# Second-layer row lookup on TensorE narrowed to the D features, with the attention score of found rows recomputed on VectorE

A Trainium2 kernel in raw Bass, reviewed for correctness before it was run.

## The reference

~~~python
import numpy as np
import jax
import jax.numpy as jnp
def _softmax(x, axis=-1):
    return jax.nn.softmax(x, axis=axis)
def _gelu(x):
    return jax.nn.gelu(x, approximate=True)
def _silu(x):
    return jax.nn.silu(x)
def _sigmoid(x):
    return jax.nn.sigmoid(x)
def _layernorm(x, axis=-1, eps=1e-05):
    m = jnp.mean(x, axis=axis, keepdims=True)
    v = jnp.var(x, axis=axis, keepdims=True)
    return (x - m) / jnp.sqrt(v + eps)
def _scatter_add(tgt, idx, src, axis=0):
    return tgt.at[idx].add(src)
def _segment_sum(src, seg, n):
    return jax.ops.segment_sum(src, seg, n)
kernel_name = 'mk_gnn_resnorm_d2_gnn_r8_e407fa'
def setup_inputs(seed: int=0):
    np.random.seed(seed)
    _w = jnp.asarray
    def _rec_inputs():
        import jax
        import jax.numpy as jnp
        _gk = jax.random.key(seed)
        x = -0.000929 + 1 * jax.random.normal(jax.random.fold_in(_gk, 1), (12500, 32), jnp.float32)
        src = jax.random.randint(jax.random.fold_in(_gk, 2), (400000,), 0, 12500, jnp.int32)
        dst = jax.random.randint(jax.random.fold_in(_gk, 3), (400000,), 0, 12500, jnp.int32)
        _o = jnp.argsort(dst, stable=True)
        src = src[_o]
        dst = dst[_o]
        edge_attr_4 = 0.00086875 + 0.999764 * jax.random.normal(jax.random.fold_in(_gk, 12), (400000, 4), jnp.float32)
        edge_attr_8 = jax.random.uniform(jax.random.fold_in(_gk, 13), (400000, 8), jnp.float32, 0.0, 1)
        return (x, src, dst, edge_attr_4, edge_attr_8)
    x, src, dst, edge_attr_4, edge_attr_8 = _rec_inputs()
    def _L0_gnn_setup():
        import jax, jax.numpy as jnp
        import numpy as np
        N = 4096
        E = 65536
        MUL = 8
        NB = 8
        HR = 64
        NTP = 4 * MUL * MUL
        AVG_NEI = 16.0
        INV_SQRT3 = 1.0 / np.sqrt(3.0)
        ALPHA = 1.0 / np.sqrt(2.0 * MUL)
        key = jax.random.key(seed)
        ks = jax.random.split(key, 12)
        h = jax.random.normal(ks[0], (N, 4 * MUL), jnp.float32)
        edge_index = jax.random.randint(ks[1], (2, E), 0, N)
        edge_sh = jax.random.normal(ks[2], (E, 4), jnp.float32)
        edge_radial = jax.random.uniform(ks[3], (E, NB), jnp.float32)
        def lin(k, fi, fo):
            return (jax.random.normal(k, (fi, fo), jnp.float32) / np.sqrt(fi)).astype(jnp.float32)
        W1 = lin(ks[4], NB, HR)
        b1 = jnp.zeros((HR,), jnp.float32)
        W2 = lin(ks[5], HR, HR)
        b2 = jnp.zeros((HR,), jnp.float32)
        W3 = lin(ks[6], HR, NTP)
        b3 = jnp.zeros((NTP,), jnp.float32)
        Ws = jax.random.normal(ks[7], (MUL, MUL), jnp.float32)
        Wv = jax.random.normal(ks[8], (MUL, MUL), jnp.float32)
        return dict(h=h, edge_index=edge_index, edge_sh=edge_sh, edge_radial=edge_radial, n_atoms=N, W1=W1, b1=b1, W2=W2, b2=b2, W3=W3, b3=b3, Ws=Ws, Wv=Wv)
    _L0_gnn_all = _L0_gnn_setup()
    _L0_gnn_in = {k: v for k, v in _L0_gnn_all.items() if k in ('W1', 'b1', 'W2', 'b2', 'W3', 'b3', 'Ws', 'Wv')}
    del _L0_gnn_all
    def _L1_gnn_setup():
        import jax, jax.numpy as jnp
        import numpy as np
        N_NODES = 12500
        N_EDGES = 200000
        DIM1 = 32
        LEAKY_SLOPE = 0.01
        key = jax.random.key(seed)
        k1, k2, k3, k4 = jax.random.split(key, 4)
        h = jax.random.normal(k1, (N_NODES, DIM1), dtype=jnp.float32)
        attn_w = jax.random.normal(k2, (2 * DIM1,), dtype=jnp.float32) * (1.0 / np.sqrt(2 * DIM1))
        src = jax.random.randint(k3, (N_EDGES,), 0, N_NODES, dtype=jnp.int32)
        dst = jax.random.randint(k4, (N_EDGES,), 0, N_NODES, dtype=jnp.int32)
        return {'h': h, 'attn_w': attn_w, 'src': src, 'dst': dst}
    _L1_gnn_all = _L1_gnn_setup()
    _L1_gnn_in = {k: v for k, v in _L1_gnn_all.items() if k in ('attn_w',)}
    del _L1_gnn_all
    return {'x': x, 'src': src, 'dst': dst, 'edge_attr_4': edge_attr_4, 'edge_attr_8': edge_attr_8, 'L0_gnn_W1': _L0_gnn_in['W1'], 'L0_gnn_b1': _L0_gnn_in['b1'], 'L0_gnn_W2': _L0_gnn_in['W2'], 'L0_gnn_b2': _L0_gnn_in['b2'], 'L0_gnn_W3': _L0_gnn_in['W3'], 'L0_gnn_b3': _L0_gnn_in['b3'], 'L0_gnn_Ws': _L0_gnn_in['Ws'], 'L0_gnn_Wv': _L0_gnn_in['Wv'], 'L1_gnn_attn_w': _L1_gnn_in['attn_w']}
def reference(x, src, dst, edge_attr_4, edge_attr_8, L0_gnn_W1, L0_gnn_b1, L0_gnn_W2, L0_gnn_b2, L0_gnn_W3, L0_gnn_b3, L0_gnn_Ws, L0_gnn_Wv, L1_gnn_attn_w):
    import jax
    import jax.numpy as jnp
    def _L0_gnn_ref(h, edge_index, edge_sh, edge_radial, n_atoms, W1, b1, W2, b2, W3, b3, Ws, Wv):
        import jax, jax.numpy as jnp
        import numpy as np
        N = 4096
        E = 65536
        MUL = 8
        NB = 8
        HR = 64
        NTP = 4 * MUL * MUL
        AVG_NEI = 16.0
        INV_SQRT3 = 1.0 / np.sqrt(3.0)
        ALPHA = 1.0 / np.sqrt(2.0 * MUL)
        src, dst = (edge_index[0], edge_index[1])
        x = jax.nn.silu(edge_radial @ W1 + b1)
        x = jax.nn.silu(x @ W2 + b2)
        tpw = x @ W3 + b3
        P = MUL * MUL
        W00 = tpw[:, 0 * P:1 * P].reshape(-1, MUL, MUL)
        W110 = tpw[:, 1 * P:2 * P].reshape(-1, MUL, MUL)
        W01 = tpw[:, 2 * P:3 * P].reshape(-1, MUL, MUL)
        W10 = tpw[:, 3 * P:4 * P].reshape(-1, MUL, MUL)
        hs = h[:, :MUL]
        hv = h[:, MUL:].reshape(-1, MUL, 3)
        hs_e = hs[src]
        hv_e = hv[src]
        sh0 = edge_sh[:, 0]
        sh1 = edge_sh[:, 1:4]
        m0 = ALPHA * (jnp.einsum('eu,euw->ew', hs_e * sh0[:, None], W00) + INV_SQRT3 * jnp.einsum('eui,ei,euw->ew', hv_e, sh1, W110))
        m1 = ALPHA * (jnp.einsum('eu,ei,euw->ewi', hs_e, sh1, W01) + jnp.einsum('eui,euw->ewi', hv_e * sh0[:, None, None], W10))
        messages = jnp.concatenate([m0, m1.reshape(-1, 3 * MUL)], axis=-1)
        agg = jax.ops.segment_sum(messages, dst, num_segments=n_atoms) / np.sqrt(AVG_NEI)
        self0 = hs @ Ws / np.sqrt(MUL)
        self1 = jnp.einsum('nui,uw->nwi', hv, Wv) / np.sqrt(MUL)
        h_self = jnp.concatenate([self0, self1.reshape(-1, 3 * MUL)], axis=-1)
        return h_self + agg
    def _L1_gnn_ref(h, attn_w, src, dst):
        import jax, jax.numpy as jnp
        import numpy as np
        N_NODES = 12500
        N_EDGES = 200000
        DIM1 = 32
        LEAKY_SLOPE = 0.01
        N, d = h.shape
        s_src = h @ attn_w[:d]
        s_dst = h @ attn_w[d:]
        e = s_src[src] + s_dst[dst]
        e = jnp.where(e >= 0, e, LEAKY_SLOPE * e)
        m = jax.ops.segment_max(e, dst, num_segments=N)
        ex = jnp.exp(e - m[dst])
        denom = jax.ops.segment_sum(ex, dst, num_segments=N)
        alpha = ex / denom[dst]
        out = jax.ops.segment_sum(h[src] * alpha[:, None], dst, num_segments=N)
        return out
    edge_index = jnp.stack([src, dst])
    x = _layernorm(x + _L0_gnn_ref(x, edge_index, edge_attr_4, edge_attr_8, 12500, L0_gnn_W1, L0_gnn_b1, L0_gnn_W2, L0_gnn_b2, L0_gnn_W3, L0_gnn_b3, L0_gnn_Ws, L0_gnn_Wv), axis=-1)
    x = _layernorm(x + _L1_gnn_ref(x, L1_gnn_attn_w, src, dst), axis=-1)
    return x
_drawn_inputs = setup_inputs
def setup_inputs(seed=0):
    import zlib
    import numpy as np
    out = dict(_drawn_inputs(seed))
    spreads = {'L0_gnn_b1': (0.0, 0.268), 'L0_gnn_b2': (0.0, 0.1), 'L0_gnn_b3': (0.0, 0.1)}
    factors = {}
    for name, (base, spread) in spreads.items():
        noise = np.random.default_rng([zlib.crc32(name.encode()), seed]).standard_normal(out[name].shape)
        drawn = base * np.exp(spread * noise) if base else spread * noise
        out[name] = jnp.asarray(drawn.astype(out[name].dtype))
    for name, factor in factors.items():
        out[name] = (out[name] * factor).astype(out[name].dtype)
    return out
~~~

## The kernel before

This version passed the check below.

Parts that the change does not touch are left out, as marked.

~~~python
from contextlib import ExitStack
import concourse.bass as bass
from concourse import mybir
ALU = mybir.AluOpType
ACT = mybir.ActivationFunctionType
AX = mybir.AxisListType.X
F32 = mybir.dt.float32
I32 = mybir.dt.int32
BF16 = mybir.dt.bfloat16
F32R = mybir.dt.float32r
P = 128
N, D = 12500, 32
E = 400000
T = E // P
MUL, NB, HR = 8, 8, 64
NTP = 4 * MUL * MUL
GT = 6
GC = GT * P
HC = GC // 2
SLOTS = 4
HALF = SLOTS // 2
ITERS = T // (GT * SLOTS)
CT = SLOTS * GT
PIECE = 8
LAST = ITERS * SLOTS
HALFWAY = ITERS // 4
LAST_T = ITERS * CT
REST = T - LAST_T
XW = 3 * MUL + 3 * MUL
NC = 6
assert 0 < REST <= GT and ITERS % 2 == 0 and SLOTS % 2 == 0 and D // PIECE == SLOTS
NJ = 98
NPAD = P * NJ
LASTJ = N - (P - 1) * NJ
FIRSTS = 800
ROW = E // FIRSTS
SEARCHES = 101
assert 0 < LASTJ <= NJ and NJ + 2 <= SEARCHES < ITERS and SEARCHES % 2 == 1
TW = D + 1
SW = D + 2
BT = 25
BLOCKS = T // BT
PAIRS = BLOCKS // 2
assert BLOCKS == 2 * PAIRS + 1
NBATCH = 7
BJ = NJ // NBATCH
SJ = 512 // D
PT = 8
PA = GT * MUL * 3 * MUL
GT1 = BT - PT
PC = PT * P
BC = BJ * TW
CHUNKS = ((0, (PT + 1) // 2), ((PT + 1) // 2, PT))
SPLITS = 2
ROUND = 12582912.0
assert PT == 8 and NBATCH * BJ == NJ and BC <= 512 and BC % 2 == 0
TPAD = (ITERS + 1) * SLOTS * GT
SPAD = max(TPAD, (BLOCKS + 1) * BT)
assert NPAD <= 4 * TPAD
ABSENT = 1 << 20
rows_end = 2 * SLOTS * HC + SLOTS * GT * XW
SHC = 4 * CT
FIRST_FOUND = 2
BX = BJ * D
XROWS = 67
XPC = HALF * P
HALF_TILES = HALF * GT
assert XROWS * 2 >= ITERS + 3 and BX % 2 == 0 and BX <= 512 and FIRST_FOUND == 2
BLOCK_STEPS = 6
PART = 6
PACE, LAG = 4, 2
BIG = 1.0e30
EPS = 1e-5
def build(nc, x, x_wide, x_t, src, src_pe, src_rows, src_pex, src_rowsx, dst, dst_firsts, dst_edges, sh, radial_t, w1, b1, w2, b2, w3, b3, w_self,
          attn, base, nodes, out):
    dst_v = dst.rearrange("(p t) -> p t", p=P)
    dst_rows = dst.rearrange("(r c) -> r c", c=ROW)
    scan0 = nc.dram_tensor("scan0", (E, D), F32, kind="Internal").ap()
    scan1 = nc.dram_tensor("scan1", (E, SW), F32, kind="Internal").ap()
    table = nc.dram_tensor("table", (NPAD, TW), F32, kind="Internal").ap()
    qrows = nc.dram_tensor("qrows", (BLOCKS + 2, PC), F32, kind="Internal").ap()
    qx = nc.dram_tensor("qx", (1, XROWS * 2 * XPC), F32, kind="Internal").ap()
    qx_rows = qx.rearrange("o (r c) -> (o r) c", r=XROWS)
    starts = nc.dram_tensor("starts", (E, 1), F32, kind="Internal").ap()
# ... lines 85 to 90 left out
    with ExitStack() as ctx:
        def sb(name, shape, dt=F32):
            return ctx.enter_context(nc.sbuf_tensor(name, shape, dt))
        def pb(name, shape):
            return ctx.enter_context(nc.psum_tensor(name, shape, F32))
        def sem(name):
            return ctx.enter_context(nc.semaphore(name))
# ... lines 98 to 102 left out
        wselfs = sb("wselfs", [D, D])
        attns = sb("attns", [P, 2 * D])
        bases = sb("bases", [P, 1 + BJ + 2 * NBATCH + 1])
        iota = bases[:, 1:1 + BJ]
# ... lines 107 to 110 left out
        with ExitStack() as fetch:
            def sb0(name, shape, dt=F32):
                return fetch.enter_context(nc.sbuf_tensor(name, shape, dt))
# ... lines 114 to 121 left out
            with ExitStack() as staged:
                x_stage = staged.enter_context(nc.sbuf_tensor("x_stage", [P, NJ * D], F32))
# ... lines 124 to 133 left out
        qb = [big[:, 3 * T + i * PC:3 * T + (i + 1) * PC] for i in range(2)]
        assert 3 * T + 2 * PC <= TPAD * 4
        dstf = sb("dstf", [P, T])
        keep = sb("keep", [P, T])
        msgs_f = sb("msgs", [P, 120 * D])
        sums_f = sb("sums", [P, 120 * D])
        prod_f = sb("prod", [P, 2 * 2 * PA])
        prod_a = [prod_f[:, 2 * i * PA:(2 * i + 1) * PA] for i in range(2)]
        prod_b = [prod_f[:, (2 * i + 1) * PA:(2 * i + 2) * PA] for i in range(2)]
        idx = sb("idx", [P, 2, CT], I32)
        def msgs(m, tiles):
# ... lines 145 to 148 left out
        v = [v_f[:, i * BJ * D:(i + 1) * BJ * D].rearrange("p (j d) -> p j d", d=D) for i in range(3)]
        amod = sb("amod", [P, BLOCKS * PT])
        rounded = prod_f[:, 0:BLOCKS * PT]
        src_pe_i = prod_f[:, BLOCKS * PT:2 * BLOCKS * PT]
        rows_at = 2 * BLOCKS * PT
        row_i32, row_q = (prod_f[0:BLOCKS + 2, rows_at + i * PC:rows_at + (i + 1) * PC] for i in range(2))
        rounded_row = row_i32
        assert rows_at + 2 * PC <= 4 * PA
        AX_COLS = XROWS * 2 * HALF
        roundedx = prod_f[:, 0:AX_COLS]
        src_pex_i = prod_f[:, AX_COLS:2 * AX_COLS]
        rowx_i32, roundedx_row = (prod_f[0:XROWS, 2 * AX_COLS + i * 2 * XPC:2 * AX_COLS + (i + 1) * 2 * XPC]
                                  for i in range(2))
        rowx_q = prod_f[0:XROWS, 3 * PA:3 * PA + 2 * XPC]
        assert 2 * AX_COLS + 4 * XPC <= 3 * PA
        mask = sb("mask", [P, 2, PT, BJ])
        enter = sb("enter", [P, ITERS + 1])
        nodes_s = sb("nodes_s", [P, SEARCHES + 1])
# ... lines 167 to 183 left out
        chainpen_r = sb("chainpen_r", [TW, P])
        fcount = sb("fcount", [P, 1])
        first_i = sb("first_i", [P, 1], I32)
        cr = [sb(f"cr{i}", [TW, P]) for i in range(6)]
        carry = sb("carry", [P, 2, TW])
        ends = sb("ends", [P, 2, TW])
        edge_row = sb("edge_row", [P, SW])
        edge_new = sb("edge_new", [P, SW])
        pm = sb("pm", [P, 4])
        agg0 = msgs_f[:, 0:NJ * D].rearrange("p (j w) -> p j w", j=NJ)
        agg1 = msgs_f[:, 0:NJ * SW].rearrange("p (j w) -> p j w", j=NJ)
        spare = msgs_f[:, 0:T]
        h1 = sums_f[:, 0:NJ * TW].rearrange("p (j w) -> p j w", j=NJ)
        tval = sb("tval", [P, NJ])
        q = [sb(f"q{i}", [P, BJ]) for i in range(6)]
        idx1 = sb("idx1", [P, 2, BT], I32)
        ring = prod_f[:, 0:2 * BT * TW].rearrange("p (k t w) -> p k t w", k=2, w=TW)
        score = sb("score", [P, 2, BT])
        diff = sb("diff", [P, 2, BT])
        got_f = [msgs_f[:, i * TW * BT:(i + 1) * TW * BT] for i in range(2)]
        got = [a.rearrange("p (f t) -> p f t", t=BT) for a in got_f]
        decay_f = msgs_f[:, 2 * TW * BT:3 * TW * BT]
        decay = decay_f.rearrange("p (f t) -> p f t", t=BT)
        enter1 = sb("enter1", [P, 1])
        run_at, run_size = 2 * BT * TW, 2 * (BT + 1) * SW
        run = prod_f[:, run_at:run_at + run_size].rearrange("p (k t w) -> p k t w", k=2, w=SW)
        picked_at = run_at + run_size
        picked = [prod_f[:, picked_at + i * BC:picked_at + (i + 1) * BC].rearrange("p (w a) -> p w a", a=BJ)
                  for i in range(2)]
        with ExitStack() as first:
            def sb1(name, shape, dt=F32):
                return first.enter_context(nc.sbuf_tensor(name, shape, dt))
            xs_f = sb1("xs", [P, max(NJ * TW, FIRSTS)])
            early = sb1("early", [P, rows_end + NC * MUL * CT + FIRSTS // 2])
            hid1 = sb1("hid1", [P, HC])
            hv = sb1("hv", [P, 2, HALF * GT, 3 * MUL])
            bprod = sb1("bprod", [P, HALF * GT, 3, MUL])
            red_0 = sb1("red", [P, NC, MUL, CT])
            tmp = sb1("tmp", [P, 3, MUL, CT])
            keep8 = sb1("keep8", [P, 2, PIECE * CT])
            junk_row = sb1("junk_row", [P, ROW])
            dst_row = sb1("dst_row", [P, ROW], I32)
        with ExitStack() as second:
            def sb2(name, shape, dt=F32):
                return second.enter_context(nc.sbuf_tensor(name, shape, dt))
            lows = sb2("lows", [P, NJ * TW], F32R)
            highs = sb2("highs", [P, NJ * TW], F32R)
            hot_f = sb2("hot", [P, NBATCH * PC], F32R)
        xs = xs_f[:, NJ * (TW - D):NJ * TW].rearrange("p (j d) -> p j d", d=D)
        assert all((b + 1) * BC <= NJ * (TW - D) + (b + 1) * BJ * D for b in range(NBATCH))
        result = xs_f[:, 0:NJ * D].rearrange("p (j d) -> p j d", d=D)
        firsts = xs_f[:, 0:FIRSTS].bitcast(I32)
        rad = early[0:2 * NB, 0:SLOTS * HC].rearrange("p (k c) -> p k c", k=SLOTS)
        hid2 = early[:, SLOTS * HC:2 * SLOTS * HC].rearrange("p (b c) -> p b c", b=2)
        rows = early[:, 2 * SLOTS * HC:rows_end].rearrange("p (k t c) -> p k t c", k=SLOTS, t=GT)
        early_red = early[:, rows_end:rows_end + NC * MUL * CT].rearrange("p (c w t) -> p c w t", c=NC, w=MUL)
        red = [red_0, early_red]
        junk = early[:, rows_end + NC * MUL * CT:].bitcast(BF16)
        def split(s, g):
            return (highs, lows)[s][:, g * BC:(g + 1) * BC]
        def hot(c):
            first_tile, end_tile = CHUNKS[c]
            return hot_f[:, NBATCH * P * first_tile:NBATCH * P * end_tile].rearrange("p (g e) -> p g e", g=NBATCH)
        hid = pb("hid", [P, 2, 512])
        tpw = [pb(f"tpw{i}", [P, 3 * 512]) for i in range(2)]
        def tpw_v(b):
            return tpw[b][:, 0:GT * NTP].rearrange("p (t c) -> p t c", t=GT)
        acc_f = fill[:, 0:TW * BT]
        acc = acc_f.rearrange("p (f t) -> p f t", t=BT)
        def bank(i):
            return tpw[i // 3][:, (i % 3) * 512:(i % 3 + 1) * 512]
        found = [bank(i) for i in range(6)] + [hid[:, i, :] for i in range(2)]
        weights_in, w3_in, dst_in, x_in = sem("weights_in"), sem("w3_in"), sem("dst_in"), sem("x_in")
        base_in, sh_in = sem("base_in"), sem("sh_in")
        edges_in, firsts_in = sem("edges_in"), sem("firsts_in")
        cleared, w3_scaled, starts_zeroed = sem("cleared"), sem("w3_scaled"), sem("starts_zeroed")
# ... lines 260 to 265 left out
        layer2_done, hid2_ready = sem("layer2_done"), sem("hid2_ready")
        x_edges_in, qx_ready, qx_out, qx_in = sem("x_edges_in"), sem("qx_ready"), sem("qx_out"), [sem(f"qx_in{i}") for i in range(2)]
        x_stage_in, x_split_ready = sem("x_stage_in"), sem("x_split_ready")
        nearx_ready, hotx_ready = sem("nearx_ready"), sem("hotx_ready")
        foundx_ready, foundx_used, maskx_ready, x_picked = sem("foundx_ready"), sem("foundx_used"), sem("maskx_ready"), sem("x_picked")
        tpw_ready, tpw_used = sem("tpw_ready"), sem("tpw_used")
        hv_ready, bprod_ready, b_ready = sem("hv_ready"), sem("bprod_ready"), sem("b_ready")
        red_ready, scaled, msgs_ready = sem("red_ready"), sem("scaled"), sem("msgs_ready")
        sums_ready, sums_stored = sem("sums_ready"), [sem(f"sums_stored{i}") for i in range(2)]
        entered = sem("entered")
        keep_ready, keep8_ready, scanned = sem("keep_ready"), sem("keep8_ready"), sem("scanned")
        firsts_counted, row_ready, dst_row_in = sem("firsts_counted"), sem("row_ready"), sem("dst_row_in")
        row_counted = sem("row_counted")
        vec_step, masks_ready, nodes_ready = sem("vec_step"), sem("masks_ready"), sem("nodes_ready")
        to_pe, from_pe, to_act, from_act = sem("to_pe"), sem("from_pe"), sem("to_act"), sem("from_act")
        x_t_in, self_ready = sem("x_t_in"), sem("self_ready")
        edge_row_in, edge_row_out = sem("edge_row_in"), sem("edge_row_out")
        edge_new_ready = sem("edge_new_ready")
        batch_in = [[sem(f"batch{l}_in{i}") for i in range(NBATCH)] for l in range(2)]
        h1_ready, table_out, starts_out = sem("h1_ready"), sem("table_out"), sem("starts_out")
        fill_in, out_ready, out_stored = sem("fill_in"), sem("out_ready"), sem("out_stored")
        idx1_in = [sem(f"idx1_in{i}") for i in range(2)]
        ring_in = [sem(f"ring_in{i}") for i in range(2)]
        ring_used, block_step, exp_ready, row0_ready = sem("ring_used"), sem("block_step"), sem("exp_ready"), sem("row0_ready")
        pe_edges_in, qrows_ready, qrows_out = sem("pe_edges_in"), sem("qrows_ready"), sem("qrows_out")
        qb_in = [sem(f"qb_in{i}") for i in range(2)]
        splits_ready, hot_ready = sem("splits_ready"), [sem(f"hot_ready{i}") for i in range(2)]
        found_ready, found_used = sem("found_ready"), sem("found_used")
        mask_ready, picked_ready = sem("mask_ready"), sem("picked_ready")
        run_ready, run_stored = sem("run_ready"), [sem(f"run_stored{i}") for i in range(2)]
        decay_ready = sem("decay_ready")
        added, scanned1 = sem("added"), sem("scanned1")
        def rows_until(it):
            if isinstance(it, int) and it == 0:
                return 16 * HALF_TILES
            return it * (16 * (HALF_TILES - 1)) + 16 * (HALF_TILES + 1)
        block = ctx.enter_context(nc.Block())
        @block.sync
        def _(sp):
            for m in range(2):
                sp.dma_start(idx[:, m, :], src[:, m * CT:(m + 1) * CT]).then_inc(idx_in[m], 16)
            sp.dma_start(rad[:, 0:HALF, :], radial_t[:, 0:HALF * HC]).then_inc(rad_in[0], 16)
            for half in range(2):
                units = slice(half * HR, (half + 1) * HR)
                sp.dma_start(b1s[units, :], b1).then_inc(weights_in, 16)
                sp.dma_start(b2s[units, :], b2).then_inc(weights_in, 16)
            sp.wait_ge(blocks_cleared, 2)
            for half in range(2):
                units = slice(half * HR, (half + 1) * HR)
                sp.dma_start(w1s[half * NB:(half + 1) * NB, units], w1).then_inc(weights_in, 16)
                sp.dma_start(w2s[units, units], w2).then_inc(weights_in, 16)
            sp.wait_ge(cleared, 1)
            sp.dma_start(w3s[0:HR, :], w3).then_inc(w3_in, 16)
            sp.dma_start(w3s[HR:HR + 1, :], b3).then_inc(w3_in, 16)
            sp.dma_start(rad[:, HALF:SLOTS, :], radial_t[:, HALF * HC:SLOTS * HC]).then_inc(rad_in[1], 16)
            sp.dma_start(sh_f[:, 0:SHC], sh[:, 0:SHC]).then_inc(sh_in, 16)
            sp.dma_start(src_pex_i.bitcast(I32), src_pex).then_inc(x_edges_in, 16)
            sp.dma_start(rowx_i32.bitcast(I32), src_rowsx).then_inc(x_edges_in, 16)
            sp.dma_start(sums_f[:, 0:T].bitcast(I32), dst_v).then_inc(dst_in, 16)
            sp.dma_start(nodes_s[:, :], nodes).then_inc(base_in, 16)
            sp.dma_start(bases[:, :], base).then_inc(base_in, 16)
            sp.dma_start(firsts[:, :], dst_firsts.to_broadcast([P, FIRSTS])).then_inc(firsts_in, 16)
            sp.dma_start(x_stage[:, :], x.rearrange("(p j) d -> p (j d)", p=P)).then_inc(x_stage_in, 16)
            sp.wait_ge(cleared, 3)
            sp.dma_start(starts_v, msgs_f[:, 0:T]).then_inc(starts_zeroed, 16)
            sp.dma_start(firsts_r[:, :], dst_edges[0:1, :].to_broadcast([TW, P])).then_inc(edges_in, 16)
            sp.dma_start(lasts_r[:, :], dst_edges[1:2, :].to_broadcast([TW, P])).then_inc(edges_in, 16)
            sp.dma_start(wselfs[:, :], w_self).then_inc(x_in, 16)
            sp.dma_start(attns[:, :], attn.to_broadcast([P, 2 * D])).then_inc(x_in, 16)
            for k in range(2):
                sp.dma_start(idx1[:, k, :], src[:, k * BT:(k + 1) * BT]).then_inc(idx1_in[k], 16)
            def refill(it, m, i=None):
# ... lines 338 to 346 left out
                if m is not None:
                    sp.wait_ge(nearx_ready, it * NBATCH)
                    sp.dma_start(qbx[1 - m][:, :], qx[:, bass.ds(it * XPC + 3 * XPC, XPC)].to_broadcast([P, XPC]))\
                      .then_inc(qx_in[1 - m], 16)
                    sp.wait_ge(scaled, it)
# ... lines 352 to 361 left out
            for k in range(2):
                sp.dma_start(qbx[k][:, :], qx[:, (FIRST_FOUND + k) * XPC:(FIRST_FOUND + k + 1) * XPC].to_broadcast([P, XPC]))\
                  .then_inc(qx_in[k], 16)
            with sp.Fori(0, ITERS // 2 - 1) as pair:
# ... lines 366 to 388 left out
            for b in range(NBATCH):
                sp.wait_ge(h1_ready, b + 1)
                if b == 0:
                    for k in range(2):
                        sp.dma_start(qb[k], qrows[k:k + 1, :].to_broadcast([P, PC])).then_inc(qb_in[k], 16)
                sp.dma_start(table_v[:, b * BJ:(b + 1) * BJ, :],
                             h1[0:P, b * BJ:(b + 1) * BJ, :]).then_inc(table_out, 16)
            sp.wait_ge(starts_out, 16 * NJ)
            sp.wait_ge(self_ready, -(-NJ // SJ))
            sp.dma_start(fill, starts_v).then_inc(fill_in, 16)
            def next_block(b, pair, k):
                sp.wait_ge(hot_ready[1], b + 1)
                sp.dma_start(qb[k], qrows[bass.ds(b + 2, 1), :].to_broadcast([P, PC])).then_inc(qb_in[k], 16)
                sp.wait_ge(ring_in[k], pair * (16 * GT1) + 16 * GT1)
                sp.dma_start(idx1[:, k, :], src[:, bass.ds(b * BT + 2 * BT, BT)]).then_inc(idx1_in[k], 16)
            def store_block(b, k):
# ... lines 405 to 426 left out
        def _(pool):
# ... lines 428 to 458 left out
            def gather_block(b, pair, k):
                pool.wait_ge(ring_used, b + 1)
                pool.wait_ge(idx1_in[k], pair * 16 + 16)
                pool.nop(nofuse=True)
                for t in range(GT1):
                    if t % PACE == 0 and t < GT1 - 1:
                        pool.wait_ge(found_ready, b * PT + PT + t // PACE * 2 - LAG)
                        pool.nop(nofuse=True)
                    gather(ring[:, k, t, :], table[:, :], idx1[:, k, t:t + 1]).then_inc(ring_in[k], 16)
            def patch(scan, width, layer):
                gather(edge_row[:, 0:width], scan[:, :], first_i[:, :]).then_inc(edge_row_in, 16)
# ... lines 470 to 518 left out
        def _(pe):
# ... lines 520 to 581 left out
            def find_rows(b):
                for c, (first_tile, end_tile) in enumerate(CHUNKS):
                    pe.wait_ge(hot_ready[c], b + 1)
                    for i in range(first_tile, end_tile):
                        pe.wait_ge(found_used, b * PT + i + 1)
                        at = (i - first_tile) * P
                        for g in range(NBATCH):
                            for s in range(SPLITS):
                                mm = pe.matmul(found[i][:, 0:BC], hot(c)[:, g, at:at + P], split(s, g),
                                               start=g == 0 and s == 0, stop=g == NBATCH - 1 and s == SPLITS - 1)
                        mm.then_inc(found_ready, 1)
# ... lines 593 to 602 left out
        def _(act):
# ... lines 604 to 655 left out
            def spread_keep(it, m, tiles):
                act.activation(keep8[:, m, 0:PIECE * tiles].rearrange("p (f t) -> p f t", t=tiles),
                               keep[:, bass.ds(it * CT, tiles)].unsqueeze(1).to_broadcast([P, PIECE, tiles]),
                               ACT.Copy).then_inc(keep8_ready, 1)
            def collect(it, m, before, tiles):
# ... lines 661 to 717 left out
            def exponents(b, k):
                act.wait_ge(block_step, b * BLOCK_STEPS + 6)
                act.activation(acc[:, D, :], diff[:, 1, :], ACT.Exp).then_inc(exp_ready, 1)
                act.activation(enter1[:, :], diff[:, 0, 0:1], ACT.Exp)
                act.activation(decay[:, :, 1:], diff[:, 0, 1:].unsqueeze(1).to_broadcast([P, TW, BT - 1]), ACT.Exp)\
                   .then_inc(decay_ready, 1)
            def rows_out(b, k):
# ... lines 725 to 739 left out
        def _(dve):
# ... lines 741 to 767 left out
            dve.sem_inc(ring_used, 2)
            dve.sem_inc(found_used, PT)
            dve.sem_inc(found_ready, PT)
            for k in range(2):
                dve.sem_inc(run_stored[k], 16)
# ... lines 773 to 786 left out
            def split_x():
                dve.wait_ge(x_stage_in, 16)
                for g in range(NBATCH):
                    whole = x_stage[:, g * BX:(g + 1) * BX].rearrange("p (j w) -> p w j", w=D)
                    hi, lo = (x_split(s, g).rearrange("p (w j) -> p w j", j=BJ) for s in range(SPLITS))
                    link(dve.tensor_copy(hi, whole))
                    ins = dve.tensor_tensor(lo, whole, hi, ALU.subtract)
                link(ins)
                dve.sem_inc(x_split_ready, 1)
# ... lines 796 to 810 left out
            def bsum(n, it, m, h, count=HALF):
# ... lines 812 to 815 left out
                dve.tensor_tensor(
                    bprod[:, 0:tiles, :, :], hv[:, h, 0:tiles, :].rearrange("p t (i u) -> p t i u", i=3),
                    sh1.rearrange("p o i t -> p (o t) i").unsqueeze(3).to_broadcast([P, tiles, 3, MUL]),
                    ALU.mult).then_inc(bprod_ready, 1)
            def bsum_end(n, h, count=HALF):
                slots, tiles = slice(h * HALF, h * HALF + count), count * GT
                dve.wait_ge(bprod_ready, n + 1)
                dve.tensor_reduce(rows[:, slots, :, 0:MUL].rearrange("p k t u -> p (k t) u"),
                                  bprod[:, 0:tiles, :, :].rearrange("p t i u -> p t u i"), AX, ALU.add)\
                   .then_inc(b_ready, 1)
            def product_a(g, k, b, n):
# ... lines 827 to 830 left out
                dve.tensor_tensor(
                    prod_a[b].rearrange("p (t w u) -> p t w u", t=GT, w=MUL),
                    w[:, :, 0:3 * MUL * MUL].rearrange("p t (w u) -> p t w u", w=MUL),
                    rows[:, k, :, 0:3 * MUL].unsqueeze(2).to_broadcast([P, GT, MUL, 3 * MUL]), ALU.mult)
            def product_b(k, b):
                w = tpw_v(b)
                tiles = slice(k % HALF * GT, (k % HALF + 1) * GT)
                dve.tensor_tensor(
                    prod_b[b].rearrange("p (t i w u) -> p t i w u", t=GT, i=3, w=MUL),
                    w[:, :, 3 * MUL * MUL:].rearrange("p t (w u) -> p t w u", w=MUL).unsqueeze(2)
                    .to_broadcast([P, GT, 3, MUL, MUL]),
                    hv[:, k // HALF, tiles, :].rearrange("p t (i u) -> p t i u", i=3).unsqueeze(3)
                    .to_broadcast([P, GT, 3, MUL, MUL]),
                    ALU.mult).then_inc(tpw_used, 1)
            def reduce_a(g, k, m):
                tiles = slice(k * GT, (k + 1) * GT)
                dve.wait_ge(tpw_used, g + 3)
                dve.tensor_reduce(red[m][:, 0:3, :, tiles].rearrange("p c w t -> p t w c"),
                                  prod_a[k % 2].rearrange("p (t w c u) -> p t w c u", t=GT, w=MUL, c=3), AX, ALU.add)
            def reduce_b(k, m):
                tiles = slice(k * GT, (k + 1) * GT)
                return dve.tensor_reduce(red[m][:, 3:NC, :, tiles].rearrange("p i w t -> p t (i w)"),
                                         prod_b[k % 2].rearrange("p (t i u) -> p t i u", t=GT, u=MUL), AX, ALU.add)
            def by_sh1(it, m, tiles):
                dve.wait_ge(red_ready, it + 1)
                dve.tensor_tensor(tmp[:, :, :, 0:tiles],
                                  red[m][:, 1:2, :, 0:tiles].to_broadcast([P, 3, MUL, tiles]),
                                  sh_v[:, m, 1:4, 0:tiles].unsqueeze(2).to_broadcast([P, 3, MUL, tiles]), ALU.mult)
            def by_sh0(it, m, tiles):
                dve.tensor_tensor(red[m][:, 2:NC, :, 0:tiles], red[m][:, 2:NC, :, 0:tiles],
                                  sh_v[:, m, 0:1, 0:tiles].unsqueeze(2).to_broadcast([P, NC - 2, MUL, tiles]),
                                  ALU.mult).then_inc(scaled, 1)
            def scalars(it, m, tiles):
# ... lines 864 to 898 left out
            def mask_x(it):
                dve.tensor_tensor(maskx[:, :, :],
                                  amodx[:, bass.ds(it * HALF + HALF, HALF)].unsqueeze(2).to_broadcast([P, HALF, BJ]),
                                  iota.unsqueeze(1).to_broadcast([P, HALF, BJ]), ALU.is_equal).then_inc(maskx_ready, 1)
            def pick_x(it, h):
                if h == 0:
                    dve.wait_ge(maskx_ready, it)
                dve.wait_ge(foundx_ready, it * 2 + h + 2)
                dve.tensor_tensor(pickedx, hid[:, 1, 0:BX].rearrange("p (w a) -> p w a", a=BJ),
                                  maskx[:, h:h + 1, :].to_broadcast([P, D, BJ]), ALU.mult).then_inc(foundx_used, 1)
            def row_x(it, h):
                row = rows[:, h * HALF + HALF - 1, GT - 1, :]
                dve.wait_ge(foundx_used, it * 2 + h)
                dve.tensor_reduce(row[:, MUL:2 * MUL], pickedx[:, 0:MUL, :], AX, ALU.add)
                dve.tensor_reduce(row[:, 2 * MUL:], pickedx, AX, ALU.add).then_inc(x_picked, 1)
            AFTER_A, AFTER_B = (0, None, None, 7), (None, 2, 5, None)
            AFTER_REDUCE_A, AFTER_REDUCE_B = (1, 3, None, 8), (None, 4, 6, None)
# ... lines 916 to 967 left out
            link(dve.tensor_scalar(chainpen_r[:, :], chain_r[:, :], BIG, -BIG, ALU.mult, ALU.add))
            link(dve.tensor_scalar(prod_f[:, 0:T], dstf[:, :], dstf[:, 0:1], 0.0, ALU.is_equal, ALU.add,
                                   accum_out=fcount[:, :]))
            dve.scalar_tensor_tensor(out=first_i[:, :], in0=fcount[:, :], scalar=-1.0, in1=bases[:, 0:1],
# ... lines 972 to 1030 left out
            link(last)
            link(dve.tensor_scalar(pen, keep[:, :], BIG, -BIG, ALU.mult, ALU.add))
            def bc(a):
                return a.unsqueeze(2).to_broadcast([P, BJ, D])
            vv = [a[0:P, :, :] for a in v]
            qq = [a[0:P, :] for a in q]
            def layernorm(dest):
                link(dve.tensor_reduce(qq[0], vv[1], AX, ALU.add))
                link(dve.tensor_scalar(qq[1], qq[0], 1.0 / D, None, ALU.mult))
                link(dve.tensor_tensor(vv[0], vv[1], bc(qq[1]), ALU.subtract))
                link(dve.tensor_tensor(vv[2], vv[0], vv[0], ALU.mult))
                link(dve.tensor_reduce(qq[0], vv[2], AX, ALU.add))
                link(dve.tensor_scalar(qq[2], qq[0], 1.0 / D, EPS, ALU.mult, ALU.add))
                dve.sem_inc(to_act, 1)
                applied()
                link(dve.reciprocal(qq[4], qq[3]))
                return dve.tensor_tensor(dest, vv[0], bc(qq[4]), ALU.mult)
            for b in range(NBATCH):
                js = slice(b * BJ, (b + 1) * BJ)
                dve.wait_ge(batch_in[0][b], 16 * BJ)
                link(dve.tensor_tensor(vv[0], agg0[0:P, js, :], bc(has_w[0:P, js]), ALU.mult))
                link(dve.tensor_tensor(vv[1], vv[0], xs[0:P, js, :], ALU.add))
                link(layernorm(h1[0:P, js, 0:D]))
                for a, dest in ((0, h1[0:P, js, D:TW].rearrange("p j o -> p (j o)")), (1, tval[0:P, js])):
                    link(dve.tensor_tensor(
                        vv[2], h1[0:P, js, 0:D],
                        attns[0:P, a * D:(a + 1) * D].unsqueeze(1).to_broadcast([P, BJ, D]), ALU.mult))
                    link(dve.tensor_reduce(dest, vv[2], AX, ALU.add))
                dve.sem_inc(h1_ready, 1)
                whole = h1[:, js, :].rearrange("p j w -> p w j")
                hi, lo = (split(s, b).rearrange("p (w j) -> p w j", j=BJ) for s in range(SPLITS))
                link(dve.tensor_copy(hi, whole))
                dve.tensor_tensor(lo, whole, hi, ALU.subtract).then_inc(splits_ready, 1)
            dve.wait_ge(fill_in, 16)
            link(dve.tensor_tensor_scan(filled, keep[:, :], fill, 0.0, ALU.mult, ALU.add))
            dve.sem_inc(to_pe, 1)
            carry_sums(1)
            link(dve.tensor_copy(carry[:, 0, 0:1], hid[:, 1, 0:1]))
            link(dve.tensor_scalar(spare, dstf[:, :], dstf[:, 0:1], carry[:, 0, 0:1], ALU.is_equal, ALU.mult))
            link(dve.tensor_tensor(filled, filled, spare, ALU.add))
            link(dve.memset(msgs_f[:, 0:3 * TW * BT], 0.0))
            link(dve.memset(run[:, 0, 0, SW - 1:SW], -BIG))
            dve.sem_inc(row0_ready, 1)
            def one_hot(b, n, k, c):
                first_tile, end_tile = CHUNKS[c]
                if c == 0:
                    dve.wait_ge(qb_in[k], n * 16 + 16)
                dve.wait_ge(found_ready, b * PT + end_tile)
                for g in range(NBATCH):
                    ins = dve.tensor_scalar(hot(c)[:, g, :], qb[k][:, first_tile * P:end_tile * P],
                                            slot_of[:, g:g + 1], None, ALU.is_equal)
                ins.then_inc(hot_ready[c], 1)
            def pick(b, n, k):
                edges = bass.ds(b * PT, PT)
                dve.tensor_tensor(mask[:, k, :, :], amod[:, edges].unsqueeze(2).to_broadcast([P, PT, BJ]),
                                  iota.unsqueeze(1).to_broadcast([P, PT, BJ]), ALU.is_equal).then_inc(mask_ready, 1)
                dve.wait_ge(mask_ready, b + 1)
                def keep_one(i):
                    dve.wait_ge(found_ready, b * PT + PT + i + 1)
                    if i > 1:
                        dve.wait_ge(picked_ready, b * PT + i - 1)
                    dve.tensor_tensor(picked[i % 2], found[i][:, 0:BC].rearrange("p (w a) -> p w a", a=BJ),
                                      mask[:, k, i:i + 1, :].to_broadcast([P, TW, BJ]), ALU.mult).then_inc(found_used, 1)
                keep_one(0)
                for i in range(PT):
                    if i + 1 < PT:
                        keep_one(i + 1)
                    dve.wait_ge(found_used, b * PT + PT + i + 1)
                    dve.tensor_reduce(ring[:, k, GT1 + i, :], picked[i % 2], AX, ALU.add).then_inc(picked_ready, 1)
                    if i + 1 == CHUNKS[0][1]:
                        one_hot(b + 1, n + k, 1 - k, 0)
                one_hot(b + 1, n + k, 1 - k, 1)
            def softmax_block(b, pair, k):
                n = b * BLOCK_STEPS
                edges = bass.ds(b * BT, BT)
                top = run[:, k, :, SW - 1]
                dve.wait_ge(ring_in[k], pair * (16 * GT1) + 16 * GT1)
                dve.wait_ge(picked_ready, b * PT + PT)
                dve.tensor_tensor(score[:, 0, :], ring[:, k, :, D], filled[:, edges], ALU.add)\
                   .then_inc(block_step, 1)
                dve.wait_ge(block_step, n + 1)
                dve.scalar_tensor_tensor(out=score[:, 1, :], in0=score[:, 0, :], scalar=0.01,
                                         in1=score[:, 0, :], op0=ALU.mult, op1=ALU.max)\
                   .then_inc(block_step, 1)
                dve.wait_ge(block_step, n + 2)
                dve.wait_ge(run_stored[k], pair * 16 + 16)
                dve.wait_ge(row0_ready, b + 1)
                dve.tensor_tensor_scan(top[:, 1:], pen[:, edges], score[:, 1, :], top[:, 0:1],
                                       ALU.add, ALU.max).then_inc(block_step, 1)
                dve.wait_ge(block_step, n + 3)
                dve.tensor_tensor(diff[:, 0, :], top[:, 0:BT], pen[:, edges], ALU.add)\
                   .then_inc(block_step, 1)
                dve.tensor_tensor(diff[:, 1, :], score[:, 1, :], top[:, 1:], ALU.subtract)\
                   .then_inc(block_step, 1)
                dve.wait_ge(block_step, n + 4)
                dve.tensor_tensor(diff[:, 0, :], diff[:, 0, :], top[:, 1:], ALU.subtract)\
                   .then_inc(block_step, 1)
                dve.wait_ge(exp_ready, b + 1)
                for f in range(0, D, MUL):
                    ins = dve.tensor_tensor(acc[:, f:f + MUL, :].rearrange("p f t -> p t f"),
                                            acc[:, D, :].unsqueeze(2).to_broadcast([P, BT, MUL]),
                                            ring[:, k, :, f:f + MUL], ALU.mult)
                ins.then_inc(ring_used, 1)
                dve.tensor_copy(run[:, 1 - k, 0, SW - 1:SW], run[:, k, BT, SW - 1:SW]).then_inc(row0_ready, 1)
                dve.wait_ge(ring_used, b + 3)
                dve.wait_ge(decay_ready, b + 1)
                first = acc[:, :, 0]
# ... lines 1138 to 1155 left out
            dve.tensor_copy(ends[:, 0, :], got[0][:, :, BT - 1])
            link(dve.tensor_copy(ends[:, 1, :], run[:, 1, 0, SW - 1:SW].to_broadcast([P, TW])))
            dve.sem_inc(to_pe, 2)
            turned(2)
# ... lines 1160 to 1191 left out
            for b in range(NBATCH):
                js = slice(b * BJ, (b + 1) * BJ)
                dve.wait_ge(batch_in[1][b], 16 * BJ)
                link(dve.reciprocal(qq[4], agg1[0:P, js, D:TW].rearrange("p j o -> p (j o)")))
                link(dve.tensor_tensor(qq[5], qq[4], has[0:P, js], ALU.mult))
                link(dve.tensor_tensor(vv[0], agg1[0:P, js, 0:D], bc(qq[5]), ALU.mult))
                link(dve.tensor_tensor(vv[1], vv[0], h1[0:P, js, 0:D], ALU.add))
                layernorm(result[0:P, js, :]).then_inc(out_ready, 1)
                dve.wait_ge(out_ready, b + 1)
def kernel(**inputs):
# ... lines 1202 to 1215 left out
    x_wide = np.concatenate([np.zeros_like(x[:, 0:MUL]), x[:, 0:MUL], x], axis=1)
    edge_tiles = src.reshape(P, BLOCKS, BT)[:, :, GT1:]
    src_rows = np.zeros((BLOCKS + 2, PT, P), src.dtype)
    src_rows[0:BLOCKS] = edge_tiles.transpose(1, 2, 0)
    src_tiles = np.zeros((P, XROWS * 2, CT), src.dtype)
# ... lines 1221 to 1241 left out
    arrays = dict(
        x=x_pad, x_wide=x_wide, x_t=x_pad.reshape(P, NJ, D).transpose(2, 1, 0), src=src_t,
        src_pe=edge_tiles.reshape(P, BLOCKS * PT), src_rows=src_rows.reshape(BLOCKS + 2, PT * P),
        src_pex=x_tiles.reshape(P, XROWS * 2 * HALF), src_rowsx=x_tiles.transpose(1, 2, 0).reshape(XROWS, 2 * XPC), dst=dst,
        dst_firsts=dst.reshape(FIRSTS, ROW)[:, 0].reshape(1, FIRSTS),
# ... lines 1247 to 1254 left out
    args = [nc.dram_tensor(k, a.shape, mybir.dt.from_np(a.dtype), kind="ExternalInput").ap()
            for k, a in arrays.items()]
    args.append(nc.dram_tensor("out_nodes", (N, D), F32, kind="ExternalOutput").ap())
# ... lines 1258 to 1263 left out
~~~

## The change

The one-hot matmul lookup for the second layer carried 33 columns per node: the 32 features of h1 and the precomputed source score. This version splits and looks up only the 32 features, which shrinks `lows`, `highs`, every matmul's moving operand and every masked pick. The score of the PT found rows of a block is rebuilt with one multiply by `attns` and one reduction into column D of `ring`, guarded by two new semaphores. Gathered rows still take their score from `table`.

~~~diff
--- before.py
+++ after.py
@@ -48,9 +48,9 @@
 PT = 8
 PA = GT * MUL * 3 * MUL
 GT1 = BT - PT
 PC = PT * P
-BC = BJ * TW
+BC = BJ * D
 CHUNKS = ((0, (PT + 1) // 2), ((PT + 1) // 2, PT))
 SPLITS = 2
 ROUND = 12582912.0
 assert PT == 8 and NBATCH * BJ == NJ and BC <= 512 and BC % 2 == 0
@@ -209,8 +209,11 @@
         run = prod_f[:, run_at:run_at + run_size].rearrange("p (k t w) -> p k t w", k=2, w=SW)
         picked_at = run_at + run_size
         picked = [prod_f[:, picked_at + i * BC:picked_at + (i + 1) * BC].rearrange("p (w a) -> p w a", a=BJ)
                   for i in range(2)]
+        by_attn_at = picked_at + 2 * BC
+        by_attn = prod_f[:, by_attn_at:by_attn_at + PT * D].rearrange("p (t d) -> p t d", d=D)
+        assert by_attn_at + PT * D <= 4 * PA
         with ExitStack() as first:
             def sb1(name, shape, dt=F32):
                 return first.enter_context(nc.sbuf_tensor(name, shape, dt))
             xs_f = sb1("xs", [P, max(NJ * TW, FIRSTS)])
@@ -225,10 +228,10 @@
             dst_row = sb1("dst_row", [P, ROW], I32)
         with ExitStack() as second:
             def sb2(name, shape, dt=F32):
                 return second.enter_context(nc.sbuf_tensor(name, shape, dt))
-            lows = sb2("lows", [P, NJ * TW], F32R)
-            highs = sb2("highs", [P, NJ * TW], F32R)
+            lows = sb2("lows", [P, NJ * D], F32R)
+            highs = sb2("highs", [P, NJ * D], F32R)
             hot_f = sb2("hot", [P, NBATCH * PC], F32R)
         xs = xs_f[:, NJ * (TW - D):NJ * TW].rearrange("p (j d) -> p j d", d=D)
         assert all((b + 1) * BC <= NJ * (TW - D) + (b + 1) * BJ * D for b in range(NBATCH))
         result = xs_f[:, 0:NJ * D].rearrange("p (j d) -> p j d", d=D)
@@ -291,8 +294,9 @@
         qb_in = [sem(f"qb_in{i}") for i in range(2)]
         splits_ready, hot_ready = sem("splits_ready"), [sem(f"hot_ready{i}") for i in range(2)]
         found_ready, found_used = sem("found_ready"), sem("found_used")
         mask_ready, picked_ready = sem("mask_ready"), sem("picked_ready")
+        by_attn_ready, found_scored = sem("by_attn_ready"), sem("found_scored")
         run_ready, run_stored = sem("run_ready"), [sem(f"run_stored{i}") for i in range(2)]
         decay_ready = sem("decay_ready")
         added, scanned1 = sem("added"), sem("scanned1")
         def rows_until(it):
@@ -1056,9 +1060,9 @@
                         vv[2], h1[0:P, js, 0:D],
                         attns[0:P, a * D:(a + 1) * D].unsqueeze(1).to_broadcast([P, BJ, D]), ALU.mult))
                     link(dve.tensor_reduce(dest, vv[2], AX, ALU.add))
                 dve.sem_inc(h1_ready, 1)
-                whole = h1[:, js, :].rearrange("p j w -> p w j")
+                whole = h1[:, js, 0:D].rearrange("p j w -> p w j")
                 hi, lo = (split(s, b).rearrange("p (w j) -> p w j", j=BJ) for s in range(SPLITS))
                 link(dve.tensor_copy(hi, whole))
                 dve.tensor_tensor(lo, whole, hi, ALU.subtract).then_inc(splits_ready, 1)
             dve.wait_ge(fill_in, 16)
@@ -1089,24 +1093,29 @@
                     dve.wait_ge(found_ready, b * PT + PT + i + 1)
                     if i > 1:
                         dve.wait_ge(picked_ready, b * PT + i - 1)
                     dve.tensor_tensor(picked[i % 2], found[i][:, 0:BC].rearrange("p (w a) -> p w a", a=BJ),
-                                      mask[:, k, i:i + 1, :].to_broadcast([P, TW, BJ]), ALU.mult).then_inc(found_used, 1)
+                                      mask[:, k, i:i + 1, :].to_broadcast([P, D, BJ]), ALU.mult).then_inc(found_used, 1)
                 keep_one(0)
                 for i in range(PT):
                     if i + 1 < PT:
                         keep_one(i + 1)
                     dve.wait_ge(found_used, b * PT + PT + i + 1)
-                    dve.tensor_reduce(ring[:, k, GT1 + i, :], picked[i % 2], AX, ALU.add).then_inc(picked_ready, 1)
+                    dve.tensor_reduce(ring[:, k, GT1 + i, 0:D], picked[i % 2], AX, ALU.add).then_inc(picked_ready, 1)
                     if i + 1 == CHUNKS[0][1]:
                         one_hot(b + 1, n + k, 1 - k, 0)
                 one_hot(b + 1, n + k, 1 - k, 1)
+                dve.wait_ge(picked_ready, b * PT + PT)
+                dve.tensor_tensor(by_attn, ring[:, k, GT1:, 0:D],
+                                  attns[:, 0:D].unsqueeze(1).to_broadcast([P, PT, D]), ALU.mult).then_inc(by_attn_ready, 1)
+                dve.wait_ge(by_attn_ready, b + 1)
+                dve.tensor_reduce(ring[:, k, GT1:, D], by_attn, AX, ALU.add).then_inc(found_scored, 1)
             def softmax_block(b, pair, k):
                 n = b * BLOCK_STEPS
                 edges = bass.ds(b * BT, BT)
                 top = run[:, k, :, SW - 1]
                 dve.wait_ge(ring_in[k], pair * (16 * GT1) + 16 * GT1)
-                dve.wait_ge(picked_ready, b * PT + PT)
+                dve.wait_ge(found_scored, b + 1)
                 dve.tensor_tensor(score[:, 0, :], ring[:, k, :, D], filled[:, edges], ALU.add)\
                    .then_inc(block_step, 1)
                 dve.wait_ge(block_step, n + 1)
                 dve.scalar_tensor_tensor(out=score[:, 1, :], in0=score[:, 0, :], scalar=0.01,
~~~

## The check

The check is the build for the chip, then a run in the instruction-level simulator with its race detector on. The run must end, and the outputs must be finite and agree with the reference within bounds. The ways it can end:

A. it passes
B. a data race: two accesses to the same memory (SBUF, PSUM or DRAM) that nothing orders, a PSUM bank conflict among them
C. a semaphore race: a wait that different increments can meet, or an increment or clear that is not ordered with a wait and can change what the wait sees
D. deadlock or hang: instructions wait on each other for ever, whether the build finds the cycle, the simulator stops, or the run times out
E. NaN or inf turns up in an output or on the way
F. wrong values: finite, but they differ from the reference by more than the check allows
G. a read of memory that was never written or still holds another tile's data, or an access out of bounds
H. the build refuses the kernel: no space, an operand or instruction that the hardware rules do not allow, or a check of the builder such as low-precision accumulation
I. the chip stops the program with an error

## The review, before the run

**Score path.** `by_attn` reads `ring[:, k, GT1:, 0:D]` after `dve.wait_ge(picked_ready, b * PT + PT)`, and the eight reductions of a block bring that count. The reduction waits on `by_attn_ready` at b + 1, with one increment per block. `softmax_block` waits on `found_scored` at b + 1, also one per block. That wait implies the old `picked_ready` one. It also orders the next block's reuse of `by_attn` and `picked`, provided block b's softmax comes before pick(b + 1); that call order is in left-out lines. Safe.

**Ring.** The pool gathers fill only slots t < GT1. The new accesses stay at GT1 and above, so column D has one writer per slot. Safe.

**prod_f layout.** `ring` ends at 1650 and `run` at 3418. Two `picked` buffers of 448 end at 4314, and `by_attn` ends at 4570, within 4·PA = 4608. The assert holds. Earlier users of that area (`prod_b[1]`) are finished by then.

**PSUM and matmul.** BC = 14·32 = 448, even and within one bank of 512 fp32. Layer 1 already uses this width as BX. Start and stop flags are unchanged. Safe.

**Shapes and operands.** The reduction is [P, 8, 32] to [P, 8]. `attns` was already consumed by VectorE in the batch loop. Safe.

**Numerics.** The score of a found row comes from hi + lo rows times `attn`. The difference from the tabled score is only rounding.

**Aliased SBUF: the least trusted place.** `first` closes before `second` opens, so `lows`, `highs` and `hot` are laid over `xs_f`, `early` and the rest. The code depends on this: `xs` sits at the end of `xs_f`, and an assert bounds how far `lows` may chase it.

- `xs_f` keeps its size, max(98·33, 800) = 3234 columns. `xs` occupies columns 98 to 3233.
- Before, `lows` had 3234 columns, so `highs` began no lower than the end of `xs_f`.
- Now `lows` has 98·32 = 3136 columns. That is 12544 bytes, a multiple of 128, so padding does not push `highs` up. `highs` begins at column 3136 of `xs_f`, and its first 98 columns cover the last 98 columns of `xs`.

The covered part is flat `xs` index 3038 to 3135: the last two features of j = 94 and all of j = 95, 96 and 97.

At b = 0 of the layer-norm loop, `link(dve.tensor_copy(hi, whole))` writes `split(0, 0)`, which is `highs[:, 0:448]`. This destroys that tail. At b = 6, js is 84 to 97, and `link(dve.tensor_tensor(vv[1], vv[0], xs[0:P, js, :], ALU.add))` reads it. Those nodes get rounded h1 features of batch 0 in place of their own residual.

The assert does not catch this. `(b + 1) * BC <= NJ * (TW - D) + (b + 1) * BJ * D` becomes 448(b+1) <= 98 + 448(b+1). It speaks only of `lows` and says nothing of where `highs` starts.

**How it shows.** Writer and reader are both on VectorE, and the copy is linked, so nothing is unordered and the race detector has no complaint. The replaced values are finite layer-norm outputs. About 380 of 12500 nodes get a wrong h1. Through `table` and the splits, roughly 3 % of all edge sources then carry wrong rows into the second layer. The error is of order one, far above any rounding bound.

**Rest of the overlay.** `hot` moves to columns 6272 to 13439, over buffers finished before `one_hot` runs. `result` covers exactly `lows` and is written last.

**Remaining doubt.** The left-out lines hold the writer of `xs`. If another engine wrote its tail without a wait before batch 0, a race would be reported first. The batch loop shows no wait for such a writer, so the writes should precede it.

Chances: A 5, B 4, C 1, D 1, E 1, F 85, G 2, H 1, I 0.

Forecast: F

## The result

The version read memory that it had not written, or went out of bounds.

~~~text
RuntimeError: Attempt to read data for sbuf tensor xs (id: 85) accessed memory that's potentially conflicting with
  - highs (line 231, 
~~~

## The repair

A later version passed the same check. Against the failing version:

~~~diff
--- before.py
+++ after.py
@@ -223,19 +223,19 @@
             bprod = sb1("bprod", [P, HALF * GT, 3, MUL])
             red_0 = sb1("red", [P, NC, MUL, CT])
             tmp = sb1("tmp", [P, 3, MUL, CT])
             keep8 = sb1("keep8", [P, 2, PIECE * CT])
             junk_row = sb1("junk_row", [P, ROW])
             dst_row = sb1("dst_row", [P, ROW], I32)
         with ExitStack() as second:
             def sb2(name, shape, dt=F32):
                 return second.enter_context(nc.sbuf_tensor(name, shape, dt))
-            lows = sb2("lows", [P, NJ * D], F32R)
+            lows = sb2("lows", [P, NJ * TW], F32R)
             highs = sb2("highs", [P, NJ * D], F32R)
             hot_f = sb2("hot", [P, NBATCH * PC], F32R)
         xs = xs_f[:, NJ * (TW - D):NJ * TW].rearrange("p (j d) -> p j d", d=D)
         assert all((b + 1) * BC <= NJ * (TW - D) + (b + 1) * BJ * D for b in range(NBATCH))
         result = xs_f[:, 0:NJ * D].rearrange("p (j d) -> p j d", d=D)
         firsts = xs_f[:, 0:FIRSTS].bitcast(I32)
         rad = early[0:2 * NB, 0:SLOTS * HC].rearrange("p (k c) -> p k c", k=SLOTS)
         hid2 = early[:, SLOTS * HC:2 * SLOTS * HC].rearrange("p (b c) -> p b c", b=2)
         rows = early[:, 2 * SLOTS * HC:rows_end].rearrange("p (k t c) -> p k t c", k=SLOTS, t=GT)
~~~

## Why

**The fault.** Two scopes share SBUF. `with ExitStack() as first:` allocates `xs_f` and closes. Then `second` allocates `lows`, `highs` and `hot` over the same columns. The kernel still reads `xs` after `lows` and `highs` have begun to be written, so the two layouts must fit together column by column.

`xs_f` has max(98·33, 800) = 3234 columns, and `xs` is the view of columns 98 to 3233. Before the change, `lows` had `NJ * TW` = 3234 columns, so `highs` began just past the end of `xs_f`. The change cut it to `lows = sb2("lows", [P, NJ * D], F32R)`, which is 3136 columns. `highs` moved down and lay over `xs_f` columns 3136 to 3233.

**Order of events.** At b = 0 the batch loop runs `link(dve.tensor_copy(hi, whole))`. There `hi` is `split(0, 0)`, that is `highs[:, 0:448]`, or columns 3136 to 3583 in `xs_f` coordinates. Batch b reads `xs` at columns 98 + 448b to 545 + 448b. Batch 5 ends at 2785 and is clear. Batch 6 reads 2786 to 3233, and its last 98 columns had been written through `highs`. The line is `link(dve.tensor_tensor(vv[1], vv[0], xs[0:P, js, :], ALU.add))`.

The message fits: a read of tensor `xs` meets memory conflicting with `highs`. Counting from the diff header, line 231 is the `return second.enter_context(...)` of `sb2`, where `highs` is allocated.

**Why the assert passed.** `assert all((b + 1) * BC <= NJ * (TW - D) + (b + 1) * BJ * D for b in range(NBATCH))` compares the end of batch b in `lows` with the first `xs` column still needed. With BC = 448 it became looser: 448(b+1) <= 98 + 448(b+1). It never mentions where `highs` starts. That had been settled only by `lows` and `xs_f` being equally long.

**The repair.** It is one line: `lows = sb2("lows", [P, NJ * TW], F32R)`. `highs` again begins no lower than column 3234, which is one past the last column of `xs`. The last 98 columns of `lows` are padding, because `split` reaches no further than 7·448 = 3136. This is a cure, since the residuals of batch 6 are no longer overwritten, and the repaired version passed the comparison with the reference.

The repair leaves everything else in the change as it was: the narrower matmuls and picks, the narrower `highs`, `by_attn`, and the semaphores `by_attn_ready` and `found_scored`. None of these needed mending.

**Not settled.** The message is cut off, so it names no reading instruction and may have listed more tensors than `highs`. Batch 6 is the only printed read that overlaps. `result` also lives in tensor `xs`, but it ends at column 3135. Readers of `xs` in left-out lines cannot be ruled out.

## On a chip

Yes, by the code: the bytes really are overwritten. VectorE would add features of batch 0 in place of the residual, in the last two features at j = 94 and in all features at j = 95 to 97, and give finite wrong values with no error. No chip run is shown, and nothing in the code would stop the program there.

## The review in hindsight

The review found the cause exactly: the shortened `lows`, `highs` starting at column 3136, the write at b = 0, the read at b = 6, and the assert that covers only `lows`. It chose the wrong letter, F, and gave G a chance of 2.

The step that went wrong was the conclusion drawn from these sentences, which are not themselves shown false: "so nothing is unordered and the race detector has no complaint. The replaced values are finite layer-norm outputs." From them the review concluded that an ordered, finite overwrite runs on until the outputs are compared. It did not ask whether the simulator lets a tensor be read where another tensor has written since. The code shows that `xs` and `highs` are separate allocations, and the overlap was already counted out. Such a read is refused when it happens, before any output exists.

There is also a slip in the count. "About 380 of 12500 nodes" covers j = 95 to 97 on 127 partitions, which is 381. The review itself said that j = 94 loses two features, and layer norm spreads those over the row, so the count is 4·127 = 508.

## What to carry to other kernels

When a buffer in an overlaid scope shrinks, recompute the start of every buffer allocated after it and compare it with whatever is still live beneath. A size that looks like slack may be holding its neighbour clear of old data. An assert that bounds one overlaid tensor says nothing of the next one, so write one for each. In this run the simulator refused, at the read, a read through one tensor that conflicted with another tensor laid over it, although by the code the overwrite was ordered and finite, so the fault showed up before any wrong output did.
